# A change to a kernel

A Trainium2 kernel in Tile. Each change is traced through the code before it is run; then its result is given, and at the end why.

## The inputs

From the reference program:

~~~python
kernel_name = 'mk_sandwich_d1_jaxref_r4_adb6c4'
~~~

The reference program's inputs, by name, type and shape:

~~~text
L0_attn_hidden_states: float32 [4, 1024, 256]
L0_attn_attention_mask: float32 [4, 256]
L0_attn_rel_embeddings: float32 [128, 256]
L0_attn_Wq: float32 [256, 256]
L0_attn_bq: float32 [256]
L0_attn_Wk: float32 [256, 256]
L0_attn_bk: float32 [256]
L0_attn_Wv: float32 [256, 256]
L0_attn_bv: float32 [256]
L0_attn_Wo: float32 [256, 256]
L0_attn_bo: float32 [256]
L0_attn_ln_scale: float32 [256]
L0_attn_ln_bias: float32 [256]
L0_ffn_W1: float32 [8, 256, 1024]
L0_ffn_b1: float32 [8, 1024]
L0_ffn_W2: float32 [8, 1024, 256]
L0_ffn_b2: float32 [8, 256]
L0_ffn_Wr: float32 [256, 8]
L0_ffn_br: float32 [8]
~~~

## The kernel

This version passes the check below. Parts that the changes do not touch are left out, as marked.

~~~python
import math
from contextlib import ExitStack
import concourse.bass as bass
import concourse.tile as tile
from concourse import mybir
from concourse._compat import with_exitstack
F32 = mybir.dt.float32
AF = mybir.ActivationFunctionType
ALU = mybir.AluOpType
AX = mybir.AxisListType
PSUM = bass.MemoryType.PSUM
DRAM = bass.MemoryType.DRAM
P = 128
B, S, C = 4, 1024, 256
NH, D = 16, 16
HP = 32
NG = 4
GH = 4
NT = S // P
NTOK = B * S
SPAN = 64
E, FF = 8, 1024
NFC = FF // P
KC = C // P
W = 512
WIN = 3 * P
TW = 255
TC, TP = P, P
HI, LO = 55, 455
QB = 4
NQ = NT // QB
KA, KM = 20, 21
TB = 256
NX = NTOK // TB - 1
SLOTS = E * NTOK + NTOK
I32 = mybir.dt.int32
SCALE = 1.0 / math.sqrt(D * 3)
@with_exitstack
def tile_layer(
    ctx: ExitStack,
    tc: tile.TileContext,
    x_d, rel_d, wq_d, bq_d, wk_d, bk_d, wv_d, bv_d, wo_d, bo_d, lns_d, lnb_d,
# ... lines 43 to 45 left out
):
    nc = tc.nc
    x_t = x_d.rearrange("b (t p) c -> b p t c", p=P)
    out_r = out_d.rearrange("b s c -> (b s) c")
    const = ctx.enter_context(tc.tile_pool(name="const", bufs=1))
    small = ctx.enter_context(tc.tile_pool(name="small", bufs=4))
    rows = ctx.enter_context(tc.tile_pool(name="rows", bufs=2))
    ident = const.tile([P, P], F32, name="ident")
    nc.sync.dma_start(out=ident, in_=ident_d)
    half = const.tile([P, NT], F32, name="half")
    nc.gpsimd.memset(half, -0.5)
    hbm = ctx.enter_context(tc.tile_pool(name="hbm", bufs=1, space=DRAM))
    x1h = hbm.tile([NTOK + P, C], F32, name="x1h")
    lists = hbm.tile([SLOTS, 1], I32, name="lists")
    b1h = hbm.tile([E, P, NFC], F32, name="b1h")
    dh = hbm.tile([E, C], F32, name="dh")
    rt = ctx.enter_context(tc.tile_pool(name="rt", bufs=1))
    def stats(agg, src):
        st = small.tile([P, 6], F32, name="st")
        nc.vector.bn_stats(out=st, in_=src)
        nc.vector.bn_aggr(out=agg, in_=st)
    def rsqrt(agg, n, eps):
        ve = small.tile([P, NT], F32, name="ve")
        rs = small.tile([P, NT], F32, name="rs")
        nc.vector.tensor_scalar(ve[:, :n], agg[:, :n, 1], eps, None, ALU.add)
        nc.gpsimd.tensor_tensor(rs[:, :n], ve[:, :n], half[:, :n], ALU.pow)
        return rs
    def normalize(dst, src, agg, rs, i):
        nc.vector.tensor_scalar(dst, src, agg[:, i, 0:1], rs[:, i : i + 1], ALU.subtract, ALU.mult)
    with ExitStack() as ax:
        wts = ax.enter_context(tc.tile_pool(name="wts", bufs=1))
        wq = wts.tile([P, KC, NG * P], F32, name="wq")
        wk = wts.tile([P, KC, NG * P], F32, name="wk")
        wv = wts.tile([P, KC, C], F32, name="wv")
        wo = wts.tile([P, KC, C], F32, name="wo")
        tab = wts.tile([P, NG, 2, TW + 1], F32, name="tab")
        bias = wts.tile([P, NG, 3], F32, name="bias")
        keep = wts.tile([P, 2], F32, name="keep")
        obb = wts.tile([P, 4, C], F32, name="obb")
        mask = wts.tile([P, 2, P], F32, name="mask")
        m4 = wts.tile([P, QB, P], F32, name="m4")
        for n, d in enumerate((bo_d, lns_d, lnb_d, bv_d)):
            nc.sync.dma_start(out=obb[:, n, :], in_=d.partition_broadcast(P))
        p_u = ax.enter_context(tc.tile_pool(name="p_u", bufs=7, space=PSUM))
        p_v = ax.enter_context(tc.tile_pool(name="p_v", bufs=1, space=PSUM))
        xin = ax.enter_context(tc.tile_pool(name="xin", bufs=3))
        xts = ax.enter_context(tc.tile_pool(name="xts", bufs=1))
        dram = ax.enter_context(tc.tile_pool(name="dram", bufs=1, space=DRAM))
        xrh = dram.tile([NTOK, C], F32, name="xrh")
        shifts = [[dram.tile([P, GH, W], F32, name=f"shift{n}{m}") for m in range(2)] for n in range(3)]
        def unit():
            return p_u.tile([P, 512], F32, name="u")
        xT = {}
        begun = {}
        def prep(b, t):
            xt = xin.tile([P, 2, C], F32, name="xt")
            nc.sync.dma_start(out=xt, in_=x_t[b][:, t : t + 2, :])
            agg = small.tile([P, NT, 2], F32, name="agg")
            for n in range(2):
                stats(agg[:, n, :], xt[:, n, :])
            begun[b, t] = xt, agg, rsqrt(agg, 2, 1e-5)
        def prep2(b, t):
            xt, agg, rs = begun.pop((b, t))
            if t == 0:
                xT[b] = xts.tile([P, KC, S], F32, name="xT")
            pm = unit()
            for n in range(2):
                normalize(xt[:, n, :], xt[:, n, :], agg, rs, n)
                for k in range(KC):
                    at = (k * 2 + n) * P
                    nc.tensor.transpose(pm[:, at : at + P], xt[:, n, k * P : (k + 1) * P], ident)
            nc.scalar.copy(xT[b][:, :, t * P : (t + 2) * P], pm.rearrange("p (k t) -> p k t", k=KC))
            for n in range(2):
                nc.gpsimd.tensor_tensor(xt[:, n, :], xt[:, n, :], obb[:, 0, :], ALU.add)
            r0 = (b * NT + t) * P
            nc.sync.dma_start(out=xrh[r0 : r0 + 2 * P, :].rearrange("(t p) c -> p t c", p=P), in_=xt)
        wr = rt.tile([P, KC, E], F32, name="wr")
        brb = rt.tile([P, E], F32, name="brb")
        iota = rt.tile([P, E], F32, name="iota")
        ebase = rt.tile([P, E], F32, name="ebase")
        ones_m = rt.tile([P, P], F32, name="ones_m")
        before = rt.tile([P, P], F32, name="before")
        ids = rt.tile([P, B * NT], I32, name="ids")
        count = rt.tile([P, E], F32, name="count")
        rb = rt.tile([P, E * NFC], F32, name="rb")
        drow = rt.tile([E, C], F32, name="drow")
        def route_setup(sp):
# ... lines 133 to 149 left out
            pad = sp.tile([P, SLOTS // P], I32, name="pad")
            nc.gpsimd.memset(pad, NTOK)
            nc.sync.dma_start(out=lists.rearrange("(p n) o -> p (n o)", p=P), in_=pad)
            zero = sp.tile([P, GH * W], F32, name="zero")
# ... lines 154 to 158 left out
        def others_setup(sp):
            b1r = sp.tile([E * NFC, P], F32, name="b1r")
            nc.sync.dma_start(out=b1r, in_=b1_d.rearrange("e (f p) -> (e f) p", p=P))
            b2r = sp.tile([E, C], F32, name="b2r")
# ... lines 163 to 165 left out
            b1c = sp.tile([P, E * NFC], F32, name="b1c")
# ... lines 167 to 172 left out
        with tc.tile_pool(name="setup", bufs=1) as sp:
            raw = sp.tile([P, 2, KC, C], F32, name="raw")
# ... lines 175 to 183 left out
            relr = sp.tile([P, C], F32, name="relr")
            nc.sync.dma_start(out=relr, in_=rel_d)
            brow = sp.tile([1, 2, C], F32, name="brow")
            for n, d in enumerate((bq_d, bk_d)):
                nc.sync.dma_start(out=brow[:, n, :], in_=d.rearrange("(o c) -> o c", o=1))
            hot = sp.tile([P, 2, W], F32, name="hot")
            nc.sync.dma_start(out=hot[:, 0, :], in_=hotc_d)
            nc.sync.dma_start(out=hot[:, 1, :], in_=hotp_d)
            gmask = sp.tile([P, NG], F32, name="gmask")
# ... lines 193 to 199 left out
            bpad = sp.tile([1, 2, NH, HP], F32, name="bpad")
# ... lines 201 to 204 left out
            bcol = sp.tile([P, 2, NG], F32, name="bcol")
# ... lines 206 to 213 left out
            row = sp.tile([P, 5], F32, name="row")
# ... lines 215 to 218 left out
            relT = sp.tile([P, KC, P], F32, name="relT")
# ... lines 220 to 223 left out
            posk = sp.tile([P, NG * P], F32, name="posk")
# ... lines 225 to 229 left out
            far = sp.tile([P, 2, NG, 2], F32, name="far")
            mix = sp.tile([P, 2, NG, P], F32, name="mix")
# ... lines 232 to 248 left out
            wT = sp.tile([P, KC, P], F32, name="wT")
            for n, w in enumerate((wq, wk)):
                for g in range(NG):
# ... lines 252 to 254 left out
                    nc.scalar.copy(wT.rearrange("p k c -> p (k c)"), pm[:, :C])
                    pm = unit()
                    for k in range(KC):
                        nc.tensor.matmul(
                            pm[:, k * P : (k + 1) * P], lhsT=wT[:, k, :], rhs=mix[:, n, g, :], start=True, stop=True
                        )
                    at = D + 2 * n
                    nc.vector.tensor_copy(
                        w[:, :, g * P : (g + 1) * P].rearrange("p k (h e) -> p k h e", e=HP)[:, :, :, at : at + 2],
                        pm[:, :C].rearrange("p (k h e) -> p k h e", k=KC, e=HP)[:, :, :, at : at + 2],
                    )
            pm = unit()
            for n in range(2):
                for g in range(NG):
                    nc.tensor.matmul(
                        pm[:, n * NG + g : n * NG + g + 1], lhsT=mix[:, n, g, :], rhs=bcol[:, n, g : g + 1],
                        start=True, stop=True,
                    )
            for g in range(NG):
                nc.vector.tensor_scalar(bias[:, g, 0:1], pm[:, g : g + 1], SCALE, row[:, 2:3], ALU.mult, ALU.add)
                nc.vector.tensor_tensor(bias[:, g, 0:1], bias[:, g, 0:1], row[:, 3:4], ALU.add)
                for j in range(2):
                    nc.vector.tensor_scalar(
                        bias[:, g, 1 + j : 2 + j], pm[:, NG + g : NG + g + 1], keep[:, j : j + 1], row[:, j : j + 1],
                        ALU.mult, ALU.add,
                    )
                    nc.vector.tensor_tensor(bias[:, g, 1 + j : 2 + j], bias[:, g, 1 + j : 2 + j], row[:, 4:5], ALU.add)
            route_setup(sp)
            others_setup(sp)
        ax.enter_context(tc.manual_schedule())
        qkp = ax.enter_context(tc.tile_pool(name="qkp", bufs=2))
        vp = ax.enter_context(tc.tile_pool(name="vp", bufs=NG + 1))
        stg = ax.enter_context(tc.tile_pool(name="stg", bufs=1))
        ring = ax.enter_context(tc.tile_pool(name="ring", bufs=4))
        ptp = ax.enter_context(tc.tile_pool(name="ptp", bufs=2))
        ctp = ax.enter_context(tc.tile_pool(name="ctp", bufs=1))
        two = ax.enter_context(tc.tile_pool(name="two", bufs=3))
        pv = p_v.tile([P, 512], F32, name="pv")
        nc.vector.memset(pv, 0.0)
        proj = {}
        def project(n, what, t):
            b, g = divmod(n, NG)
            gs, ts = slice(g * P, (g + 1) * P), slice(t, t + 512)
            if (n, what) not in proj:
                for m in ("q",) if what == "q" else ("k", "k_hi"):
                    proj[n, m] = qkp.tile([P, S], F32, name=m)
            w = wq if what == "q" else wk
            pm = unit()
            for kc in range(KC):
                nc.tensor.matmul(pm, lhsT=w[:, kc, gs], rhs=xT[b][:, kc, ts], start=(kc == 0), stop=(kc == KC - 1))
            if what == "q":
                nc.scalar.activation(proj[n, "q"][:, ts], pm, AF.Identity, bias=bias[:, g, 0:1], scale=SCALE)
            else:
                nc.scalar.activation(
                    proj[n, "k_hi"][:, ts], pm, AF.Identity, bias=bias[:, g, 1:2], scale=keep[:, 0:1]
                )
                nc.scalar.activation(proj[n, "k"][:, ts], pm, AF.Identity, bias=bias[:, g, 2:3], scale=keep[:, 1:2])
        vals = {}
        def values(b, t):
            if t == 0:
                vals[b] = []
                for g in range(NG):
                    v = vp.tile([P, NT, GH, D + 1], F32, name="v")
                    nc.gpsimd.memset(v[:, :, :, D:], 1.0)
                    vals[b].append(v)
            pm = unit()
            for j in range(2):
                for kc in range(KC):
                    nc.tensor.matmul(
                        pm[:, j * C : (j + 1) * C], lhsT=xT[b][:, kc, (t + j) * P : (t + j + 1) * P],
                        rhs=wv[:, kc, :], start=(kc == 0), stop=(kc == KC - 1),
                    )
            for j in range(2):
                for g in range(NG):
                    nc.vector.tensor_tensor(
                        vals[b][g][:, t + j, :, :D],
                        pm[:, j * C + g * GH * D : j * C + (g + 1) * GH * D].rearrange("p (h e) -> p h e", e=D),
                        obb[:, 3, g * GH * D : (g + 1) * GH * D].rearrange("p (h e) -> p h e", e=D), ALU.add,
                    )
        near, ends = {}, {}
        def tables(u):
            n, i = divmod(u, NT)
            g = n % NG
            ts = slice(i * P, (i + 1) * P)
            us = [unit() for _ in range(GH)]
            for m, src in enumerate(("q", "k")):
                for h in range(GH):
                    r = h * HP
                    nc.tensor.matmul(
                        us[h][:, m * (TW + 1) : (m + 1) * (TW + 1)], lhsT=proj[n, src][r : r + D, ts],
                        rhs=tab[r : r + D, g, m, :], start=True, stop=True,
                    )
            st = stg.tile([P, GH, 2, TW + 1], F32, name="stage")
            for h in range(GH):
                nc.scalar.copy(st[:, h].rearrange("p m w -> p (m w)"), us[h][:, : 2 * (TW + 1)])
            en = small.tile([P, 2, GH], F32, name="ends")
            nc.gpsimd.tensor_copy(en, st[:, :, :, TW].rearrange("p h m -> p m h"))
            ends[u] = en
            both = []
            for m, (c0, what, bufs) in enumerate(((TC, "qpos", 3), (TP, "kpos", 4))):
                dt = shifts[u % 3][m]
                nc.sync.dma_start(out=dt[:, :, c0 : c0 + TW], in_=st[:, :, m, :TW])
                both.append(ring.tile([P, GH, WIN], F32, name=what, bufs=bufs))
            for m in range(2):
                dt = shifts[u % 3][m]
                skew = bass.AP(tensor=dt.tensor, offset=dt.offset + P - 1, ap=[[GH * W - 1, P], [W, GH], [1, WIN]])
                nc.sync.dma_start(out=both[m], in_=skew)
            near[u] = both
        def mend(u):
            i = u % NT
            for m, skip, c0 in ((0, 0, 0), (1, NT - 1, 2 * P)):
                if i != skip:
                    for h in range(GH):
                        w = near[u][m][:, h, c0 : c0 + P]
                        nc.vector.scalar_tensor_tensor(w, mask[:, m, :], ends[u][:, m, h : h + 1], w, ALU.mult, ALU.add)
        kept, most = {}, {}
        def runs(i):
            x0 = max(i - 1, 0)
            z = min(i + 2, NT)
            xs = [(x0, z, False)]
            if x0 + 4 > NT:
                xs.insert(0, (NT - 4, x0, True))
            else:
                xs.insert(0, (z, x0 + 4, False))
            lo, hi = min(x0, NT - 4), x0 + 4
            ys = []
            if lo > 0:
                ys.append((0, lo, True))
            if hi < NT:
                ys.append((hi, NT, False))
            return xs, ys
        def first_x(u):
            n, i = divmod(u, NT)
            a, z = max(i - 1, 0), min(i + 2, NT)
            nw, w0 = (z - a) * P, (a - i + 1) * P
            xs, _ = runs(i)
            us = [unit() for _ in range(GH)]
            for h in range(GH):
                for c in range(a, z):
                    at = (i - c + 1) * P
                    nc.tensor.matmul(
                        us[h][:, (c - a) * P : (c - a + 1) * P], lhsT=near[u - i + c][1][:, h, at : at + P], rhs=ident,
                        start=(c == a), stop=False, is_transpose=True,
                    )
            for c0, c1, small_k in xs:
                for h in range(GH):
                    r = h * HP
                    at = 0 if c0 == a else nw
                    nc.tensor.matmul(
                        us[h][:, at : at + (c1 - c0) * P], lhsT=proj[n, "q"][r : r + KA, i * P : (i + 1) * P],
                        rhs=proj[n, "k_hi" if small_k else "k"][r : r + KA, c0 * P : c1 * P],
                        start=False, stop=(c0 == a),
                    )
            sn = ring.tile([P, GH, WIN], F32, name="kept", bufs=5)
            mx = small.tile([P, GH, 3], F32, name="mx")
            for h in range(GH):
                nc.vector.tensor_tensor_reduce(
                    out=sn[:, h, w0 : w0 + nw], in0=us[h][:, :nw], in1=near[u][0][:, h, w0 : w0 + nw],
                    scale=1.0, scalar=-3.0e38, op0=ALU.add, op1=ALU.max, accum_out=mx[:, h, 0:1],
                )
                nc.vector.tensor_reduce(mx[:, h, 1:2], us[h][:, nw:], AX.X, ALU.max)
            kept[u], most[u] = sn, mx
        def first_y(u):
            n, i = divmod(u, NT)
            a, z = max(i - 1, 0), min(i + 2, NT)
            nw, w0 = (z - a) * P, (a - i + 1) * P
            _, ys = runs(i)
            us = [unit() for _ in range(GH)]
            at = 0
            for c0, c1, small_k in ys:
                for h in range(GH):
                    r = h * HP
                    nc.tensor.matmul(
                        us[h][:, at : at + (c1 - c0) * P], lhsT=proj[n, "q"][r : r + KA, i * P : (i + 1) * P],
                        rhs=proj[n, "k_hi" if small_k else "k"][r : r + KA, c0 * P : c1 * P], start=True, stop=True,
                    )
                at += (c1 - c0) * P
            mx = most.pop(u)
            for h in range(GH):
                nc.vector.tensor_reduce(mx[:, h, 2:3], us[h], AX.X, ALU.max)
            nc.vector.tensor_reduce(m4[:, i % QB, KM - 1 :: HP], mx, AX.X, ALU.max, negate=True)
            for h in range(GH):
                w = kept[u][:, h, w0 : w0 + nw]
                j = h * HP + KM - 1
                nc.gpsimd.tensor_scalar(w, w, m4[:, i % QB, j : j + 1], 1.0, ALU.add, ALU.mult)
        def maxima(blk):
            n, qb = divmod(blk, NQ)
            pm = unit()
            for t in range(QB):
                nc.tensor.transpose(pm[:, t * P : (t + 1) * P], m4[:, t, :], ident)
            w = proj[n, "q"][:, qb * 512 : (qb + 1) * 512]
            nc.vector.tensor_tensor(w, w, pm, ALU.add)
        def second(blk, c):
            n, qb = divmod(blk, NQ)
            t0 = qb * QB
            us = [unit() for _ in range(GH)]
            a, z = max(c - 1, t0), min(c + 2, t0 + QB)
            for h in range(GH):
                for t in range(a, z):
                    at = (c - t + 1) * P
                    nc.tensor.matmul(
                        us[h][:, (t - t0) * P : (t - t0 + 1) * P], lhsT=kept[n * NT + t][:, h, at : at + P], rhs=ident,
                        start=(t == a), stop=False, is_transpose=True,
                    )
            todo = []
            if a >= z:
                todo.append((t0, t0 + QB, t0 > c))
            else:
                if a > t0:
                    todo.append((t0, a, False))
                if z < t0 + QB:
                    todo.append((z, t0 + QB, True))
            for f0, f1, small_k in todo:
                for h in range(GH):
                    r = h * HP
                    nc.tensor.matmul(
                        us[h][:, (f0 - t0) * P : (f1 - t0) * P],
                        lhsT=proj[n, "k_hi" if small_k else "k"][r : r + KM, c * P : (c + 1) * P],
                        rhs=proj[n, "q"][r : r + KM, f0 * P : f1 * P], start=(a >= z), stop=True,
                    )
            pt = ptp.tile([P, GH, 512], F32, name="pt")
            for h in range(GH):
                nc.scalar.activation(pt[:, h, :], us[h], AF.Exp)
            return pt
        ctxs = {}
        def attend(blk, c, pt, first, last):
            n, qb = divmod(blk, NQ)
            b, g = divmod(n, NG)
            for h in range(GH):
                nc.tensor.matmul(
                    pv[h * HP : h * HP + D + 1, :], lhsT=vals[b][g][:, c, h, :], rhs=pt[:, h, :], start=first, stop=last
                )
            if not last:
                return
            sv = two.tile([P, 512], F32, name="sv")
            nc.scalar.copy(sv, pv)
            tails.append((blk, sv))
        tails = []
        def divide(blk, sv):
            n, qb = divmod(blk, NQ)
            b, g = divmod(n, NG)
            if b not in ctxs:
                ctxs[b] = ctp.tile([P, NT, C], F32, name="ctx")
            pm = unit()
            for t in range(QB):
                nc.tensor.transpose(pm[:, t * P : (t + 1) * P], sv[:, t * P : (t + 1) * P], ident)
            pw = pm.rearrange("p (t h e) -> p t h e", t=QB, e=HP)
            rc = small.tile([P, QB, GH], F32, name="rc")
            nc.vector.reciprocal(rc, pw[:, :, :, D])
            for t in range(QB):
                nc.vector.tensor_tensor(
                    ctxs[b][:, qb * QB + t, g * GH * D : (g + 1) * GH * D].rearrange("p (h e) -> p h e", e=D),
                    pw[:, t, :, :D], rc[:, t, :].unsqueeze(2).to_broadcast([P, GH, D]), ALU.mult,
                )
            if g == NG - 1 and qb == NQ - 1:
                finish(b)
        def others(e):
            w2 = ctp.tile([P, NFC, C], F32, name="w2", tag="o")
            nc.sync.dma_start(out=w2, in_=w2_d[e].rearrange("(f p) c -> p f c", p=P))
            lift = rows.tile([P, NFC, E], F32, name="lift")
            nc.vector.tensor_copy(lift, rb[:, e * NFC : (e + 1) * NFC].unsqueeze(2).to_broadcast([P, NFC, E]))
            nc.vector.memset(lift[:, :, e : e + 1], 0.0)
            begun[e] = w2, lift
        def others2(e):
            w2, lift = begun.pop(e)
            pm = unit()
            for f in range(NFC):
                nc.tensor.matmul(pm[:E, :C], lhsT=lift[:, f, :], rhs=w2[:, f, :], start=(f == 0), stop=(f == NFC - 1))
            nc.vector.tensor_tensor(drow, drow, pm[:E, :C], ALU.add)
            if e == E - 1:
                nc.sync.dma_start(out=dh, in_=drow)
        queue = []
        def finish(b):
            ctx_, o = ctxs[b], ctp.tile([P, NT, C], F32, name="o")
            agg = [small.tile([P, NT, 2], F32, name="agg") for _ in range(3)]
            rs, keep_ = {}, {}
            def turn(t):
                pm = unit()
                for n in range(2):
                    for k in range(KC):
                        at = (n * KC + k) * P
                        nc.tensor.transpose(pm[:, at : at + P], ctx_[:, t + n, k * P : (k + 1) * P], ident)
                cT = two.tile([P, 512], F32, name="cT", tag="sv")
                nc.scalar.copy(cT, pm)
                xr = xin.tile([P, 2, C], F32, name="xr", tag="xt")
                r0 = (b * NT + t) * P
                nc.sync.dma_start(out=xr, in_=xrh[r0 : r0 + 2 * P, :].rearrange("(t p) c -> p t c", p=P))
                keep_[t] = cT, xr
            def out_proj(t):
                cT, xr = keep_.pop(t)
                pm = unit()
                for n in range(2):
                    for k in range(KC):
# ... lines 548 to 554 left out
                if t == NT - 2:
                    rs[0] = rsqrt(agg[0], NT, 1e-7)
            def scale(t):
                for n in range(2):
                    normalize(o[:, t + n, :], o[:, t + n, :], agg[0], rs[0], t + n)
                for n, op in ((1, ALU.mult), (2, ALU.add)):
                    for j in range(2):
                        nc.gpsimd.tensor_tensor(o[:, t + j, :], o[:, t + j, :], obb[:, n, :], op)
            def scaled(t):
                for n in range(2):
                    stats(agg[1][:, t + n, :], o[:, t + n, :])
                if t == NT - 2:
                    rs[1] = rsqrt(agg[1], NT, 1e-5)
                xt = xin.tile([P, 2, C], F32, name="xt")
                nc.sync.dma_start(out=xt, in_=x_t[b][:, t : t + 2, :])
                keep_[t] = xt
            def residual(t):
                xt = keep_.pop(t)
                for n in range(2):
                    normalize(o[:, t + n, :], o[:, t + n, :], agg[1], rs[1], t + n)
                nc.gpsimd.tensor_tensor(o[:, t : t + 2, :], o[:, t : t + 2, :], xt, ALU.add)
                r0 = (b * NT + t) * P
                nc.sync.dma_start(out=x1h[r0 : r0 + 2 * P, :].rearrange("(t p) c -> p t c", p=P), in_=o[:, t : t + 2, :])
            def again(t):
                for n in range(2):
                    stats(agg[2][:, t + n, :], o[:, t + n, :])
                if t == NT - 2:
                    rs[2] = rsqrt(agg[2], NT, 1e-5)
            lg = small.tile([P, NT, E], F32, name="lg", bufs=2)
            def logits(t):
                xn = two.tile([P, 2, C], F32, name="xn", tag="sv")
                pm = unit()
                for n in range(2):
                    normalize(xn[:, n, :], o[:, t + n, :], agg[2], rs[2], t + n)
                    for k in range(KC):
                        at = (n * KC + k) * P
                        nc.tensor.transpose(pm[:, at : at + P], xn[:, n, k * P : (k + 1) * P], ident)
                x2 = two.tile([P, 512], F32, name="x2", tag="sv")
                nc.scalar.copy(x2, pm)
                keep_[t] = x2
# ... lines 595 to 608 left out
            acc = small.tile([P, NT, E], F32, name="acc", bufs=2)
            def choose():
                mx = small.tile([P, NT], F32, name="big")
                nc.vector.tensor_reduce(mx, lg, AX.X, ALU.max)
                io = iota.unsqueeze(1).to_broadcast([P, NT, E])
                nc.vector.tensor_tensor(lg, lg, mx.unsqueeze(2).to_broadcast([P, NT, E]), ALU.is_equal)
                nc.vector.tensor_tensor(lg, lg, io, ALU.mult)
                ix = small.tile([P, NT], F32, name="ix")
                nc.vector.tensor_reduce(ix, lg, AX.X, ALU.min)
                nc.vector.tensor_tensor(lg, io, ix.unsqueeze(2).to_broadcast([P, NT, E]), ALU.is_equal)
                for t in range(NT):
                    nc.vector.tensor_copy(acc[:, t, :], count)
                    nc.vector.tensor_tensor(count, count, lg[:, t, :], ALU.add)
            def place():
                pm = unit()
                pk = pm[:, : NT * E]
                nc.tensor.matmul(pk, lhsT=before, rhs=lg.rearrange("p n e -> p (n e)"), start=True, stop=False)
                nc.tensor.matmul(pk, lhsT=ones_m, rhs=acc.rearrange("p n e -> p (n e)"), start=False, stop=True)
                nc.vector.tensor_tensor(
                    acc, pk.rearrange("p (n e) -> p n e", e=E), ebase.unsqueeze(1).to_broadcast([P, NT, E]), ALU.add
                )
                nc.vector.tensor_tensor(acc, acc, lg, ALU.mult)
                sl = small.tile([P, NT], F32, name="sl")
                nc.vector.tensor_reduce(sl, acc, AX.X, ALU.add)
                si = small.tile([P, NT], I32, name="si")
                nc.vector.tensor_copy(si, sl)
                keep_[NT] = si
            def scatter(t):
                nc.gpsimd.indirect_dma_start(
                    out=lists[:, :], out_offset=bass.IndirectOffsetOnAxis(ap=keep_[NT][:, t : t + 1], axis=0),
                    in_=ids[:, b * NT + t : b * NT + t + 1], in_offset=None,
                )
            pairs = range(0, NT, 2)
            for t in pairs:
                queue.append((turn, t))
                if t:
                    queue.append((out_proj, t - 2))
            queue.append((out_proj, NT - 2))
            for f in (scale, scaled, residual, again):
                for t in pairs:
                    queue.append((f, t))
            for t in pairs:
                queue.append((logits, t))
                if t:
                    queue.append((logits2, t - 2))
            queue.append((logits2, NT - 2))
            queue.append((choose,))
            queue.append((place,))
            for t in range(NT):
                queue.append((scatter, t))
        NU = B * NG * NT
        ORDER = {0: list(range(NT)), 1: [(3 + c) % NT for c in range(NT)]}
        pend = []
        def keys(blk, m):
            order = ORDER[blk % NQ]
            c = order[m]
            pt = second(blk, c)
            step = (blk, c, pt, m == 0, m == NT - 1)
            return step
        for what in ("q", "k"):
            for t in (0, 512):
                project(0, what, t)
        tables(0)
        tables(1)
        mend(0)
        mend(1)
        def slot():
            if queue:
                f, *args = queue.pop(0)
                f(*args)
        for u in range(NU + QB):
            n, i = divmod(u, NT)
            b, g = divmod(n, NG)
            blk, s = u // QB - 1, u % QB
            if u + 2 < NU:
                tables(u + 2)
            if blk >= 0 and s == 0:
                maxima(blk)
            if u < NU and s == 0:
                first_x(u)
            if blk >= 0:
                pend.append(keys(blk, 2 * s))
            if u < NU and s != 0:
                first_x(u)
            slot()
            if len(pend) > 1:
                attend(*pend.pop(0))
            if u < NU:
                first_y(u)
            if tails:
                divide(*tails.pop(0))
            if blk >= 0:
                pend.append(keys(blk, 2 * s + 1))
            slot()
            if len(pend) > 1:
                attend(*pend.pop(0))
            if u < NU:
                if u % 3 == 1 and u // 3 < E:
                    others(u // 3)
                if u % 3 == 0 and 1 <= u // 3 <= E:
                    others2(u // 3 - 1)
                if g == 0 and i < 4:
                    values(b, 2 * i)
                if n + 1 < NU // NT:
                    if i == 4:
                        project(n + 1, "q", 0)
                        project(n + 1, "k", 0)
                    elif i == 5:
                        project(n + 1, "k", 512)
                    elif i == 6:
                        project(n + 1, "q", 512)
                    if g == NG - 1 and b + 1 < B:
                        if 1 <= i < 5:
                            prep2(b + 1, 2 * i - 2)
                        if i < 4:
                            prep(b + 1, 2 * i)
            if u < NU:
                slot()
            if u + 2 < NU:
                mend(u + 2)
        attend(*pend.pop(0))
        divide(*tails.pop(0))
        while queue:
            slot()
    wpool = ctx.enter_context(tc.tile_pool(name="wpool", bufs=2))
    def load_w1(e):
        w = wpool.tile([P, KC, FF], F32, name="w1")
        nc.sync.dma_start(out=w, in_=w1_d[e].rearrange("o (k p) f -> p (o k) f", p=P))
        return w
    def load_w2(e):
        w = wpool.tile([P, NFC, C], F32, name="w2")
        nc.sync.dma_start(out=w, in_=w2_d[e].rearrange("o (f p) c -> p (o f) c", p=P))
        return w
    p_h = ctx.enter_context(tc.tile_pool(name="p_h", bufs=4, space=PSUM))
    p_y = ctx.enter_context(tc.tile_pool(name="p_y", bufs=2, space=PSUM))
    p_x = ctx.enter_context(tc.tile_pool(name="p_x", bufs=2, space=PSUM))
    xg = ctx.enter_context(tc.tile_pool(name="xg", bufs=4))
    hp = ctx.enter_context(tc.tile_pool(name="hp", bufs=2))
    bp = ctx.enter_context(tc.tile_pool(name="bp", bufs=3))
    plan = ctx.enter_context(tc.tile_pool(name="plan", bufs=1))
    TT = TB // P
    def blocks():
        pm = p_x.tile([P, 512], F32, name="px")
        nc.tensor.matmul(pm[:, :E], lhsT=ones_m, rhs=count, start=True, stop=True)
        num = plan.tile([P, E], F32, name="num")
        nc.vector.tensor_copy(num, pm[:, :E])
        steps = plan.tile([P, NX], F32, name="steps")
        nc.gpsimd.iota(steps, pattern=[[1, NX]], base=0, channel_multiplier=0, allow_small_or_imprecise_dtypes=True)
        scaled = plan.tile([P, NX], F32, name="scaled")
        nc.vector.tensor_scalar(scaled, steps, float(TB), float(TB), ALU.mult, ALU.add)
        over = plan.tile([P, E, NX], F32, name="over")
        nc.vector.tensor_tensor(
            over, num.unsqueeze(2).to_broadcast([P, E, NX]), scaled.unsqueeze(1).to_broadcast([P, E, NX]), ALU.is_gt
        )
        cum = plan.tile([P, E + 1], F32, name="cum")
        nc.vector.memset(cum, 0.0)
        nc.vector.tensor_reduce(cum[:, 1:], over, AX.X, ALU.add)
        for e in range(1, E):
            nc.vector.tensor_tensor(cum[:, e + 1 : e + 2], cum[:, e + 1 : e + 2], cum[:, e : e + 1], ALU.add)
        hot = plan.tile([P, NX, E + 1], F32, name="hot")
        nc.vector.tensor_tensor(
            hot, cum.unsqueeze(1).to_broadcast([P, NX, E + 1]), steps.unsqueeze(2).to_broadcast([P, NX, E + 1]), ALU.is_le
        )
        one = plan.tile([P, NX, E], F32, name="one")
        nc.vector.tensor_tensor(one, hot[:, :, :E], hot[:, :, 1:], ALU.subtract)
        base = plan.tile([P, E], F32, name="base")
        nc.vector.tensor_scalar(base, cum[:, :E], -float(TB), -float(E * NTOK), ALU.mult, ALU.add)
        nc.vector.tensor_tensor(base, base, ebase, ALU.add)
        at = plan.tile([P, NX, E], F32, name="at")
        nc.vector.tensor_tensor(
            at, base.unsqueeze(1).to_broadcast([P, NX, E]), scaled.unsqueeze(2).to_broadcast([P, NX, E]), ALU.add
        )
        nc.vector.tensor_tensor(at, at, one, ALU.mult)
        num_e = plan.tile([P, E], F32, name="num_e")
        nc.vector.tensor_scalar(num_e, iota, float(E), None, ALU.add)
        nc.vector.tensor_tensor(one, one, num_e.unsqueeze(1).to_broadcast([P, NX, E]), ALU.mult)
        both = plan.tile([P, 2, NX], F32, name="both")
        nc.vector.tensor_reduce(both[:, 0, :], at, AX.X, ALU.add)
        nc.vector.tensor_scalar(both[:, 0, :], both[:, 0, :], float(E * NTOK), None, ALU.add)
        nc.vector.tensor_reduce(both[:, 1, :], one, AX.X, ALU.add)
        res = plan.tile([P, 2, NX], I32, name="res")
        nc.vector.tensor_copy(res, both)
        return res
    def fetch(e, slot):
        it = bp.tile([P, TT], I32, name="it", bufs=4)
        nc.sync.dma_start(out=it, in_=lists[slot, :].rearrange("(p n) o -> p (n o)", n=TT))
        b1s = bp.tile([P, NFC], F32, name="b1s")
        nc.sync.dma_start(out=b1s, in_=b1h[e].rearrange("o p f -> (o p) f"))
        ds_ = bp.tile([1, C], F32, name="ds")
        nc.sync.dma_start(out=ds_, in_=dh[e])
        x = xg.tile([P, TT, C], F32, name="x")
# ... lines 800 to 804 left out
        agg = small.tile([P, NT, 2], F32, name="agg")
# ... lines 806 to 808 left out
        x2T = hp.tile([P, KC, TB], F32, name="x2T", bufs=3)
        for n in range(TT):
            xn = rows.tile([P, C], F32, name="xn")
            normalize(xn, x[:, n, :], agg, rs, n)
            pm = p_x.tile([P, 512], F32, name="px")
# ... lines 814 to 817 left out
    def layer1(w1, x2T, b1s):
        h = hp.tile([P, NFC, TB], F32, name="h")
        for f0 in range(0, NFC, 2):
            ph = p_h.tile([P, 2, TB], F32, name="ph")
# ... lines 822 to 835 left out
    def layer2(w2, h, it, x, ds_):
        agg = small.tile([P, NT, 2], F32, name="agg")
        py = p_y.tile([P, TT, C], F32, name="py")
# ... lines 839 to 844 left out
        for n in range(TT):
            y = rows.tile([P, C], F32, name="o", bufs=5)
# ... lines 847 to 853 left out
    NB = E + NX
    which = {}
    def place(i):
        if i < E:
            return slice(i, i + 1), slice(i * NTOK, i * NTOK + TB)
        s = nc.sync.value_load(found[0:1, 0, i - E : i - E + 1], min_val=0, max_val=E * NTOK)
        e = nc.sync.value_load(found[0:1, 1, i - E : i - E + 1], min_val=0, max_val=E - 1)
        return bass.ds(e, 1), bass.ds(s, TB)
    def begin(i):
        e, slot = place(i)
        which[i] = fetch(e, slot), (load_w1(e), load_w2(e))
# ... lines 865 to 870 left out
_INS = [
# ... lines 872 to 875 left out
def _bucket(r):
    a = abs(r)
    if a <= 32:
        return 31 if a < 32 else 32
    n = math.ceil(round(math.log(a / 32) / math.log(127 / 32) * 31, 9)) + 32
    return n if r > 0 else -n
def _constants():
# ... lines 883 to 897 left out
    iota = np.tile(np.arange(E, dtype=np.float32) - E, (P, 1))
    return {"ident": np.eye(P, dtype=np.float32), "hotc": hotc, "hotp": hotp, "gmask": gmask,
            "sel": sel, "esel": esel, "iota": iota}
def kernel(**inputs):
# ... lines 902 to 908 left out
    for name, a in given.items():
        arrays[f"in_{name}_dram"] = a
        args.append(nc.dram_tensor(f"in_{name}_dram", a.shape, mybir.dt.from_np(a.dtype), kind="ExternalInput").ap())
    out = nc.dram_tensor("out_dram", (B, S, C), F32, kind="ExternalOutput").ap()
# ... lines 913 to 917 left out
~~~

## The check

Each version is built for the chip and then run in the instruction-level simulator with its race detector on. The run must end, and the outputs must be finite and agree with the reference within bounds. A version can fail by a data race, a semaphore race, a deadlock, NaN or inf, wrong values, a read of memory that it has not written, or a refusal by the build. The simulator fills memory that was never written with NaN and refuses most reads of bytes that still belong to an earlier tile. Tile gives a tile its slot at its first write; tiles of one tag take their slots in the order in which the code first writes them, while other ready work may be reordered; a deadlock over slots is found when the kernel is built.

## Change 1, to the kernel above

~~~diff
--- before.py
+++ after.py
@@ -49,7 +49,6 @@
     out_r = out_d.rearrange("b s c -> (b s) c")
     const = ctx.enter_context(tc.tile_pool(name="const", bufs=1))
     small = ctx.enter_context(tc.tile_pool(name="small", bufs=4))
-    rows = ctx.enter_context(tc.tile_pool(name="rows", bufs=2))
     ident = const.tile([P, P], F32, name="ident")
     nc.sync.dma_start(out=ident, in_=ident_d)
     half = const.tile([P, NT], F32, name="half")
@@ -297,7 +296,7 @@
             gs, ts = slice(g * P, (g + 1) * P), slice(t, t + 512)
             if (n, what) not in proj:
                 for m in ("q",) if what == "q" else ("k", "k_hi"):
-                    proj[n, m] = qkp.tile([P, S], F32, name=m)
+                    proj[n, m] = qkp.tile([P, S - 2 * P if m == "k_hi" else S], F32, name=m)
             w = wq if what == "q" else wk
             pm = unit()
             for kc in range(KC):
@@ -305,8 +304,9 @@
             if what == "q":
                 nc.scalar.activation(proj[n, "q"][:, ts], pm, AF.Identity, bias=bias[:, g, 0:1], scale=SCALE)
             else:
+                tl = min(t + 512, S - 2 * P)
                 nc.scalar.activation(
-                    proj[n, "k_hi"][:, ts], pm, AF.Identity, bias=bias[:, g, 1:2], scale=keep[:, 0:1]
+                    proj[n, "k_hi"][:, t:tl], pm[:, : tl - t], AF.Identity, bias=bias[:, g, 1:2], scale=keep[:, 0:1]
                 )
                 nc.scalar.activation(proj[n, "k"][:, ts], pm, AF.Identity, bias=bias[:, g, 2:3], scale=keep[:, 1:2])
         vals = {}
@@ -350,23 +350,18 @@
             en = small.tile([P, 2, GH], F32, name="ends")
             nc.gpsimd.tensor_copy(en, st[:, :, :, TW].rearrange("p h m -> p m h"))
             ends[u] = en
-            both = []
-            for m, (c0, what, bufs) in enumerate(((TC, "qpos", 3), (TP, "kpos", 4))):
-                dt = shifts[u % 3][m]
-                nc.sync.dma_start(out=dt[:, :, c0 : c0 + TW], in_=st[:, :, m, :TW])
-                both.append(ring.tile([P, GH, WIN], F32, name=what, bufs=bufs))
-            for m in range(2):
-                dt = shifts[u % 3][m]
-                skew = bass.AP(tensor=dt.tensor, offset=dt.offset + P - 1, ap=[[GH * W - 1, P], [W, GH], [1, WIN]])
-                nc.sync.dma_start(out=both[m], in_=skew)
-            near[u] = both
-        def mend(u):
-            i = u % NT
-            for m, skip, c0 in ((0, 0, 0), (1, NT - 1, 2 * P)):
-                if i != skip:
-                    for h in range(GH):
-                        w = near[u][m][:, h, c0 : c0 + P]
-                        nc.vector.scalar_tensor_tensor(w, mask[:, m, :], ends[u][:, m, h : h + 1], w, ALU.mult, ALU.add)
+            for m, c0 in ((1, TP), (0, TC)):
+                nc.sync.dma_start(out=shifts[u % 3][m][:, :, c0 : c0 + TW], in_=st[:, :, m, :TW])
+        def skewed(u, m):
+            dt = shifts[u % 3][m]
+            near[u, m] = nr = ring.tile([P, GH, WIN], F32, name=("qpos", "kpos")[m], bufs=(2, 4)[m])
+            skew = bass.AP(tensor=dt.tensor, offset=dt.offset + P - 1, ap=[[GH * W - 1, P], [W, GH], [1, WIN]])
+            nc.sync.dma_start(out=nr, in_=skew)
+        def mend(u, m):
+            if u % NT != (0, NT - 1)[m]:
+                for h in range(GH):
+                    w = near[u, m][:, h, (0, 2 * P)[m] : (P, 3 * P)[m]]
+                    nc.vector.scalar_tensor_tensor(w, mask[:, m, :], ends[u][:, m, h : h + 1], w, ALU.mult, ALU.add)
         kept, most = {}, {}
         def runs(i):
             x0 = max(i - 1, 0)
@@ -383,19 +378,24 @@
             if hi < NT:
                 ys.append((hi, NT, False))
             return xs, ys
+        banks = {}
+        def turn_x(u):
+            n, i = divmod(u, NT)
+            a, z = max(i - 1, 0), min(i + 2, NT)
+            us = banks["x", u] = [unit() for _ in range(GH)]
+            for h in range(GH):
+                for c in range(a, z):
+                    at = (i - c + 1) * P
+                    nc.tensor.matmul(
+                        us[h][:, (c - a) * P : (c - a + 1) * P], lhsT=near[u - i + c, 1][:, h, at : at + P], rhs=ident,
+                        start=(c == a), stop=False, is_transpose=True,
+                    )
         def first_x(u):
             n, i = divmod(u, NT)
             a, z = max(i - 1, 0), min(i + 2, NT)
             nw, w0 = (z - a) * P, (a - i + 1) * P
             xs, _ = runs(i)
-            us = [unit() for _ in range(GH)]
-            for h in range(GH):
-                for c in range(a, z):
-                    at = (i - c + 1) * P
-                    nc.tensor.matmul(
-                        us[h][:, (c - a) * P : (c - a + 1) * P], lhsT=near[u - i + c][1][:, h, at : at + P], rhs=ident,
-                        start=(c == a), stop=False, is_transpose=True,
-                    )
+            us = banks.pop(("x", u))
             for c0, c1, small_k in xs:
                 for h in range(GH):
                     r = h * HP
@@ -405,11 +405,11 @@
                         rhs=proj[n, "k_hi" if small_k else "k"][r : r + KA, c0 * P : c1 * P],
                         start=False, stop=(c0 == a),
                     )
-            sn = ring.tile([P, GH, WIN], F32, name="kept", bufs=5)
+            sn = ring.tile([P, GH, WIN], F32, name="kept", bufs=6)
             mx = small.tile([P, GH, 3], F32, name="mx")
             for h in range(GH):
                 nc.vector.tensor_tensor_reduce(
-                    out=sn[:, h, w0 : w0 + nw], in0=us[h][:, :nw], in1=near[u][0][:, h, w0 : w0 + nw],
+                    out=sn[:, h, w0 : w0 + nw], in0=us[h][:, :nw], in1=near[u, 0][:, h, w0 : w0 + nw],
                     scale=1.0, scalar=-3.0e38, op0=ALU.add, op1=ALU.max, accum_out=mx[:, h, 0:1],
                 )
                 nc.vector.tensor_reduce(mx[:, h, 1:2], us[h][:, nw:], AX.X, ALU.max)
@@ -444,10 +444,10 @@
                 nc.tensor.transpose(pm[:, t * P : (t + 1) * P], m4[:, t, :], ident)
             w = proj[n, "q"][:, qb * 512 : (qb + 1) * 512]
             nc.vector.tensor_tensor(w, w, pm, ALU.add)
-        def second(blk, c):
+        def turn_near(blk, c):
             n, qb = divmod(blk, NQ)
             t0 = qb * QB
-            us = [unit() for _ in range(GH)]
+            us = banks["s", blk, c] = [unit() for _ in range(GH)]
             a, z = max(c - 1, t0), min(c + 2, t0 + QB)
             for h in range(GH):
                 for t in range(a, z):
@@ -456,6 +456,11 @@
                         us[h][:, (t - t0) * P : (t - t0 + 1) * P], lhsT=kept[n * NT + t][:, h, at : at + P], rhs=ident,
                         start=(t == a), stop=False, is_transpose=True,
                     )
+        def second(blk, c):
+            n, qb = divmod(blk, NQ)
+            t0 = qb * QB
+            us = banks.pop(("s", blk, c))
+            a, z = max(c - 1, t0), min(c + 2, t0 + QB)
             todo = []
             if a >= z:
                 todo.append((t0, t0 + QB, t0 > c))
@@ -511,7 +516,7 @@
         def others(e):
             w2 = ctp.tile([P, NFC, C], F32, name="w2", tag="o")
             nc.sync.dma_start(out=w2, in_=w2_d[e].rearrange("(f p) c -> p f c", p=P))
-            lift = rows.tile([P, NFC, E], F32, name="lift")
+            lift = small.tile([P, NFC, E], F32, name="lift", bufs=2)
             nc.vector.tensor_copy(lift, rb[:, e * NFC : (e + 1) * NFC].unsqueeze(2).to_broadcast([P, NFC, E]))
             nc.vector.memset(lift[:, :, e : e + 1], 0.0)
             begun[e] = w2, lift
@@ -659,74 +664,88 @@
         NU = B * NG * NT
         ORDER = {0: list(range(NT)), 1: [(3 + c) % NT for c in range(NT)]}
         pend = []
+        def where(blk, m):
+            return blk, ORDER[blk % NQ][m]
         def keys(blk, m):
-            order = ORDER[blk % NQ]
-            c = order[m]
-            pt = second(blk, c)
-            step = (blk, c, pt, m == 0, m == NT - 1)
-            return step
+            c = ORDER[blk % NQ][m]
+            pend.append((blk, c, second(blk, c), m == 0, m == NT - 1))
+        def sums(keep):
+            if len(pend) > keep:
+                attend(*pend.pop(0))
+        def extras(u):
+            n, i = divmod(u, NT)
+            b, g = divmod(n, NG)
+            if u >= NU:
+                return
+            if u % 3 == 1 and u // 3 < E:
+                others(u // 3)
+            if u % 3 == 0 and 1 <= u // 3 <= E:
+                others2(u // 3 - 1)
+            if g == 0 and i < 4:
+                values(b, 2 * i)
+            if n + 1 < NU // NT:
+                if i == 4:
+                    project(n + 1, "q", 0)
+                    project(n + 1, "k", 0)
+                elif i == 5:
+                    project(n + 1, "k", 512)
+                elif i == 6:
+                    project(n + 1, "q", 512)
+                if g == NG - 1 and b + 1 < B:
+                    if 1 <= i < 5:
+                        prep2(b + 1, 2 * i - 2)
+                    if i < 4:
+                        prep(b + 1, 2 * i)
         for what in ("q", "k"):
             for t in (0, 512):
                 project(0, what, t)
         tables(0)
         tables(1)
-        mend(0)
-        mend(1)
+        for u, m in ((0, 1), (1, 1), (0, 0)):
+            skewed(u, m)
+            mend(u, m)
         def slot():
             if queue:
                 f, *args = queue.pop(0)
                 f(*args)
         for u in range(NU + QB):
-            n, i = divmod(u, NT)
-            b, g = divmod(n, NG)
             blk, s = u // QB - 1, u % QB
+            one = u < NU
+            two_ = blk >= 0
+            if two_ and s == 0:
+                maxima(blk)
+            extras(u)
+            if one:
+                turn_x(u)
+                first_x(u)
             if u + 2 < NU:
                 tables(u + 2)
-            if blk >= 0 and s == 0:
-                maxima(blk)
-            if u < NU and s == 0:
-                first_x(u)
-            if blk >= 0:
-                pend.append(keys(blk, 2 * s))
-            if u < NU and s != 0:
-                first_x(u)
+            if u + 1 < NU:
+                skewed(u + 1, 0)
+            if u + 2 < NU:
+                skewed(u + 2, 1)
+            sums(1)
             slot()
-            if len(pend) > 1:
-                attend(*pend.pop(0))
-            if u < NU:
+            if two_:
+                turn_near(*where(blk, 2 * s))
+                keys(blk, 2 * s)
+            if one:
                 first_y(u)
+            if u + 1 < NU:
+                mend(u + 1, 0)
+            sums(1)
+            slot()
             if tails:
                 divide(*tails.pop(0))
-            if blk >= 0:
-                pend.append(keys(blk, 2 * s + 1))
-            slot()
-            if len(pend) > 1:
-                attend(*pend.pop(0))
-            if u < NU:
-                if u % 3 == 1 and u // 3 < E:
-                    others(u // 3)
-                if u % 3 == 0 and 1 <= u // 3 <= E:
-                    others2(u // 3 - 1)
-                if g == 0 and i < 4:
-                    values(b, 2 * i)
-                if n + 1 < NU // NT:
-                    if i == 4:
-                        project(n + 1, "q", 0)
-                        project(n + 1, "k", 0)
-                    elif i == 5:
-                        project(n + 1, "k", 512)
-                    elif i == 6:
-                        project(n + 1, "q", 512)
-                    if g == NG - 1 and b + 1 < B:
-                        if 1 <= i < 5:
-                            prep2(b + 1, 2 * i - 2)
-                        if i < 4:
-                            prep(b + 1, 2 * i)
-            if u < NU:
+            if two_:
+                turn_near(*where(blk, 2 * s + 1))
+                keys(blk, 2 * s + 1)
+            if one:
                 slot()
             if u + 2 < NU:
-                mend(u + 2)
-        attend(*pend.pop(0))
+                mend(u + 2, 1)
+        while pend:
+            sums(0)
         divide(*tails.pop(0))
         while queue:
             slot()
@@ -746,6 +765,7 @@
     hp = ctx.enter_context(tc.tile_pool(name="hp", bufs=2))
     bp = ctx.enter_context(tc.tile_pool(name="bp", bufs=3))
     plan = ctx.enter_context(tc.tile_pool(name="plan", bufs=1))
+    rows = ctx.enter_context(tc.tile_pool(name="rows", bufs=2))
     TT = TB // P
     def blocks():
         pm = p_x.tile([P, 512], F32, name="px")
~~~

### Trace

1. Hunks in order.
   - Pool `rows` moves from the top to after `plan`.
   - `k_hi` narrows from 1024 to 768 columns, and its activation writes `t:tl` from `pm[:, : tl - t]`.
   - `tables` only stores to `shifts` (m=1 first). `skewed(u, m)` loads tag "qpos" (bufs 3 to 2) or "kpos" (4). `mend` takes m, and `near` is keyed `(u, m)`.
   - `first_x` splits into `turn_x` and `first_x`, `second` into `turn_near` and `second`, through dict `banks`.
   - "kept" goes from 5 to 6 bufs.
   - `lift` moves to `small`, bufs 2.
   - The main loop is reordered, with new helpers `where`, `keys`, `sums`, `extras`.

2. `rows`: does any call reach the name before its new assignment? Printed users are `lift` (moved to `small`), `xn` in fetch and `y` in layer2; the last two run after `plan`. Parts of `out_proj`, `logits2` and the setup functions are left out and are not guessed at. In space, the attention phase loses `rows` and 2 KiB of `k_hi`. It gains 512 bytes of `lift`, while the 6 KiB "qpos" loses is what "kept" gains. The later pool lies in the region that `ax` released. Growth is negative where it is tight.

3. `k_hi` columns: is anything past 768 read?
   - In `first_x` at i=7, x0=6 and the True run is (4, 6), ending at 768. At i=6 it is (4, 5). At i=5, x0+4=8 is not above NT, so there is no True run.
   - In `first_y`, `(0, lo, True)` has lo at most 4.
   - In `second`, `(z, t0 + QB, True)` needs c+2 < 8, so c=5 at most, columns 640 to 768. `t0 > c` gives c at most 3.
   - Writes: t=0 gives tl=512; t=512 gives tl=768 with `pm[:, :256]`.

   All 768 columns are written and none beyond is read.

4. `near` for m=1. The preamble loads and mends (0,1) and (1,1). Trip u runs `turn_x(u)`, which reads u-1, u and u+1; u+1 was loaded and mended in trip u-1. `skewed(u + 2, 1)` follows and takes the slot of u-2, last read by `turn_x(u-1)`. Four live tiles, four slots. At i=0 or 7, a and z drop the missing neighbour.

5. `near` for m=0. Preamble (0,0); trip u loads u+1 after `first_x(u)`, into the slot of u-1, whose last reader is `first_x(u-1)`. Two slots suffice. `mend(u + 1, 0)` comes in the same trip, ahead of `first_x(u+1)`. `ends[u+1]`, made in trip u-1, is read in trip u; at most two are live against four.

6. `shifts`: is index 0 overwritten before its delayed read? `tables(u+2)` writes set (u+2)%3 in trip u, and `skewed(u+2, 0)` reads it in trip u+1. The next writer is `tables(u+5)` in trip u+3. The Trainium skill's DMA page says one queue does not order two dependent DMAs, so the completion wait matters; both sides are accesses of the same DRAM tile, which Tile tracks through `dt.tensor`. Distance and tracking both hold.

7. "kept" with 6 slots, now that `first_x(u)` always precedes `turn_near`. Block 0 (trips 4-7, c=0..7) last reads tiles 0 at trip 4, 1 and 2 at trip 5, 3 at trip 6. Overwriters are 6, 7, 8, 9, at trips 6, 7, 8, 9. Block 1 (trips 8-11, order 3,4,5,6,7,0,1,2) last reads 4 and 5 at trip 9, 6 and 7 at trip 10; overwriters 10, 11, 12, 13. Each overwrite follows in program order.

8. PSUM: does `banks` hold units across other allocations? `turn_x(u)` and `first_x(u)` are adjacent, as are `turn_near` and `keys`. At most four of seven are held, and the next units need only evacuations already issued. The transposes with `start=(c == a)` clear each bank once, and the following matmuls use `start=False` in that same bank. By the skill's PSUM page they add where transposes wrote and overwrite clear columns. For a >= z, `turn_near` writes nothing and `second` uses `start=True`.

9. `pt` (2 bufs). Trip 4 leaves pend at 2. In trip 5 `sums(1)` attends pt0 before `keys` makes the third tile, then pt1 before the fourth. Trip 8 attends block 0's last step at the second `sums(1)`, before `divide`. At the end u=131 leaves two; `while pend: sums(0)` drains them, appending `sv`, and the single `divide` calls `finish(3)`. The PE queue keeps `pv` groups in order, and the copy of `pv` precedes the next group's first write by tile dependency.

10. `extras` now runs early. At i=4 `project(n+1, ...)` takes the q/k slots of n-1, last used at i=3. `tables` needs the new q at i=6, after q0 and k0. `xT[b+1]` is written at g=3, where no `xT[b]` read remains. `values(b+1, 0)` takes the fifth `v` slot and those of g=0..2; `v[b][3]` stays for the pending attends. `maxima` ahead of `tables` adds only zeros to the rows `tables` reads; it also precedes the `first_y` that rewrites `m4`.

11. `queue` against tag "sv" (3 bufs) and "xt" (3 bufs). `finish(0)` comes in `divide` at U=36. One entry runs in that trip, then entries 3k-2 to 3k in trip U+k. `sv` appears at U+4 (beside a `scale`) and U+8 (beside `again`, with `divide` before `logits(0)`), so it never sits between x2 tiles.
    The four `scaled` calls are entries 12-15 and each loads an "xt"; the fourth must await `residual(0)`, entry 16. Could the sync queue then stall a predecessor of entry 16? Entry 15 ends trip U+5, entry 16 is the first slot of U+6. Between them: `mend(43, 1)`, `turn_x(42)`, `first_x(42)`, `tables(44)`, `skewed`, one attend. Their inputs, including `skewed(43, 1)`, `skewed(42, 0)` and the stores that free `stage`, were issued on sync before entry 15. `tables(44)`'s stores queue behind, but nothing ahead of `residual(0)` on VectorE or GpSimd reads their results. The stall therefore resolves; U=68 and U=100 fall at the same offsets.

12. Weighing: no fault found. The riskiest point is the blocked fourth "xt" load now spanning a trip boundary; it is closed by `slot()` standing before `turn_near` and by `mend(u + 1, 0)` coming only afterwards. The riskiest new access is the two-slot "qpos" load, closed by `skewed(u + 1, 0)` standing after `first_x(u-1)`, the last reader of the slot it takes. The forecast is a pass, the unseen lines that might name `rows` being the main remaining risk.

Verdict before the run: it passes the check (chance of passing: 86 in 100).

### Result

The version passed the check.

## Why change 1 passed

A near version deadlocked:

~~~text
DeadlockException: Deadlock detected!
Tile kept_1737 (needed by I-1739, InstCustomDveAnt from kernel.py::416) is waiting for a slot of tag 'kept' (without tag= or offset=, a tile's tag is its name) of pool 'ring' (bufs=5); all of that tag's slots are held by kept_1057, kept_1196, kept_1344, kept_1463, kept_1583.
Tile u_1750 (needed by I-1754, InstMatmult from kernel.py::343) is waiting for a slot of tag 'u' (without tag= or offset=, a tile's tag is its name) of pool 'p_u' (bufs=7); all of that tag's slots are held by u_1713, u_1714, u_1715, u_1716, u_1747, u_1748, u_1749.
If the tiles on a line above must be live at the same time, raise bufs= for their tag or give some of them another tag.
[cut]
~~~

From that version to this one (the hunks that bear on the fault; 11 others are left out):

~~~diff
--- before.py
+++ after.py
@@ -411,9 +406,9 @@
                         start=False, stop=(c0 == a),
                     )
-            sn = ring.tile([P, GH, WIN], F32, name="kept", bufs=5)
+            sn = ring.tile([P, GH, WIN], F32, name="kept", bufs=6)
             mx = small.tile([P, GH, 3], F32, name="mx")
             for h in range(GH):
                 nc.vector.tensor_tensor_reduce(
-                    out=sn[:, h, w0 : w0 + nw], in0=us[h][:, :nw], in1=near[u][0][:, h, w0 : w0 + nw],
+                    out=sn[:, h, w0 : w0 + nw], in0=us[h][:, :nw], in1=near[u, 0][:, h, w0 : w0 + nw],
                     scale=1.0, scalar=-3.0e38, op0=ALU.add, op1=ALU.max, accum_out=mx[:, h, 0:1],
                 )
~~~

The place most likely to break is the slot count of `kept`, held by `bufs=6`. Block 1 starts at trip 8 with order 3, 4, 5, 6, 7, 0, 1, 2, and `turn_near` for c reads tiles c-1 to c+1. Tile 4 is therefore last read for c=5, in trip 9. The new loop calls `first_x(u)` before `turn_near`. With five slots, `first_x(9)` needs tile 4's slot for tile 9 before that read is issued. With six, tile 10 takes the slot, a trip later.

The near version's message fits this. `kept_1737`, likely tile 9, waits while five `kept` tiles, likely 4 to 8, hold every slot. The banks `u_1713` to `u_1716`, likely from `turn_x(9)`, cannot be drained. `tables(11)` gets three more banks and its fourth, `u_1750`, waits. The tensor engine thus likely never reaches the `turn_near` that would free tile 4. Of the differing lines, `bufs=5` against `bufs=6` answers the message.

In the earlier passing kernel five sufficed because, for `s != 0`, `keys(blk, 2 * s)` stood before `first_x(u)`.

The rule comes from the message and the stated slot behaviour: when all of a tag's slots are held, a first write waits until a slot's last reader has run. The build stopped the near version, so nothing reached a chip.

The trace in hindsight. The forecast was right. Step 7 decided it: it noted that `first_x(u)` now precedes `turn_near`, and that tile 4's last read is in trip 9 while its overwriter is tile 10. The recount agrees, and five slots would make the overwriter tile 9, in the same trip. Step 8's count of four banks held out of seven also stands once the `kept` write can proceed.

Step 1 wrongly lists `keys` among the new helpers: it stood in the earlier kernel and is only rewritten, which does not affect the forecast. The other steps recount as true. Step 10's claim that `maxima` adds only zeros to the rows `tables` reads rests on `m4` being zeroed in lines left out. The pass settles for the simulator the doubts about `rows`, the fourth `xt` load and the two-slot "qpos".

To carry over. When a loop is reordered so that a tile's producer comes ahead of the consumer that frees an older tile of the same tag, recount the live tiles at that point for every iteration order the loop uses, here the rotated `ORDER[1]`, against `bufs`.
